# A change to a kernel

A Trainium2 kernel in raw Bass. Each change is traced through the code before it is run; then its result is given, and at the end why.

## The inputs

The reference program's inputs, by name, type and shape:

~~~text
L0_attn_x: float32 [2, 1024, 128]
L0_attn_Wq: float32 [128, 128]
L0_attn_bq: float32 [128]
L0_attn_Wk: float32 [128, 128]
L0_attn_bk: float32 [128]
L0_attn_Wv: float32 [128, 128]
L0_attn_bv: float32 [128]
L0_ffn_router_w: float32 [8, 128]
L0_ffn_w1: float32 [8, 128, 512]
L0_ffn_b1: float32 [8, 512]
L0_ffn_w2: float32 [8, 512, 128]
L0_ffn_b2: float32 [8, 128]
L0_c: float32 [2, 128]
L0_wmod: float32 [128, 768]
L1_attn_Wq: float32 [128, 1024]
L1_attn_Wk: float32 [128, 1024]
L1_attn_Wv: float32 [128, 1024]
L1_attn_Wo: float32 [1024, 128]
L1_attn_rel_emb: float32 [32, 16]
L1_ffn_wi: float32 [512, 128]
L1_ffn_bi: float32 [512]
L1_ffn_wo: float32 [128, 512]
L1_ffn_bo: float32 [128]
L1_ffn_lora_A: float32 [8, 16, 128]
L1_ffn_lora_B: float32 [8, 512, 16]
L1_ffn_gate_w: float32 [8, 128]
L1_ffn_gate_b: float32 [8]
L1_c: float32 [2, 128]
L1_wmod: float32 [128, 768]
~~~

## The kernel

This version passes the check below. Parts that the changes do not touch are left out, as marked.

~~~python
from contextlib import ExitStack
import numpy as np
import concourse.bass as bass
from concourse import mybir
F32 = mybir.dt.float32
F32R = mybir.dt.float32r
BF16 = mybir.dt.bfloat16
U32 = mybir.dt.uint32
I32 = mybir.dt.int32
ALU = mybir.AluOpType
ACT = mybir.ActivationFunctionType
AX = mybir.AxisListType
P = 128
B, S, D = 2, 1024, 128
TB = S // P
NT = B * TB
E = 8
F = 512
FC = F // P
N = B * S
CAP = -(-3 * N // (2 * E))
CT = CAP // P
# ... lines 23 to 32 left out
UNITS = PAIRS * B
TILES = UNITS * TB
GROUPS = TILES // 2
FILLS = TILES // 4
# ... lines 37 to 49 left out
def build(nc, rel_hot, L0_attn_x, L0_attn_Wq, L0_attn_bq, L0_attn_Wk, L0_attn_bk, L0_attn_Wv, L0_attn_bv,
# ... lines 51 to 54 left out
    with ExitStack() as ctx:
        ctx.enter_context(nc.allow_non_contiguous_dma(reason="small weight rearrangements"))
        def sb(name, shape, dt=F32):
# ... lines 58 to 60 left out
        slots_in = nc.dram_tensor("slots_in", (E * CAP + N, D), F32, kind="Internal").ap()
        slots_out = nc.dram_tensor("slots_out", (E * CAP, D), F32, kind="Internal").ap()
        bias_vec = nc.dram_tensor("bias_vec", (H, VEC), F32, kind="Internal")
        x = sb("x", [P, NT, D])
        with nc.sbuf_tensor("rows_mod", [P, NT, D], F32) as rows_mod:
            pass
        masked = sb("masked", [P, 2, 2, 512], F32R)
        with nc.sbuf_tensor("arena", [P, 8 * N], F32) as arena:
# ... lines 69 to 77 left out
        bst = sb("bst", [P, NT, 6])
        mv = sb("mv", [P, NT, 2])
# ... lines 80 to 100 left out
        st = sb("st", [P, 8, NT])
# ... lines 102 to 106 left out
        slotT = part(arena, 8192, E * CAP)
        slot_rows = part(arena, 11264, E * CAP).rearrange("p (t d) -> p t d", t=E * CT)
        wmod = [part(arena, 14336, 768), part(arena, 15104, 768)]
        siluT = part(arena, 15872, 4)
        before = part(arena, 15876, 64).bitcast(BF16)
        ones = part(arena, 15940, 64).bitcast(BF16)
        hot1b = part(arena, 16004, 68).bitcast(BF16).rearrange("p (t e) -> p t e", e=E)
        slot_s = part(arena, 16072, NT).bitcast(U32)
        slot_g = part(arena, 16088, NT).bitcast(U32)
        iota_n = part(arena, 16104, NT)
# ... lines 117 to 120 left out
        v0 = part(flat, 2 * N, N).rearrange("p (t d) -> p t d", t=NT)
# ... lines 122 to 137 left out
        tmp1 = tmp[:, 0:NT, :]
# ... lines 139 to 150 left out
        zero_rows = part(arena, 11264, E * CAP)
        SC = [ps("SC0", 2 * 512), ps("SC1", 2 * 512)]
        PTW = ps("PT", 2 * 512)
        PT = [PTW[:, 0:512], PTW[:, 512:1024]]
# ... lines 155 to 157 left out
        four = [PT[0], PT[1], CX[:, :], MI[:, :]]
        vec_banks = [PT[0], SC[0][:, 0:512], PT[1], SC[1][:, 0:512]]
        four_sc = [SC[0][:, 0:512], SC[0][:, 512:1024], SC[1][:, 0:512], SC[1][:, 512:1024]]
        sems = {}
        def ev(name):
            if name not in sems:
                sems[name] = ctx.enter_context(nc.semaphore("s_" + name))
            return sems[name]
# ... lines 166 to 176 left out
        def quarter(k):
            return slice(4 * k, 4 * k + 4)
        def batches_until(n, b):
            return 2 * n + b + (1 if (n, b) < (2, 0) else 0)
        def tiles(b):
            return slice(b * TB, (b + 1) * TB)
        fills0 = [(kind, b, half) for b in range(B) for half in range(2) for kind in "qkv"]
        fill_banks = [PT[0], PT[1], four_sc[3], CX[:, :], MI[:, :], four_sc[1],
                      PT[1], four_sc[1], four_sc[3], four_sc[2], PT[1], four_sc[1]]
        order0 = list(range(TB)) + list(range(NT - 1, TB - 1, -1))
        issued0 = (0, 1, 3, 4, 2, 5, 6, 7, 8, 9, 10, 11)
        def width0(i):
            return (order0[i] % TB + 1) * P
        def scores_bank0(i):
            return SC[(i + 1) % 2]
        def load_strips(sp, p):
            sp.dma_start(strips[:, p % 2, :, :],
                         bass.AP(bias_vec, p * (2 * VEC), [[1, P], [VEC, 2], [1, STRIP]])).then_inc(ev("strips%d" % (p % 2)), 16)
        def load_weights(sp, p):
            for n, w in enumerate((L1_attn_Wq, L1_attn_Wk, L1_attn_Wv)):
                sp.dma_start(wpair[:, p % 2, n, :], w[:, bass.ts(p, P)]).then_inc(ev("ld_pair"), 16)
# ... lines 198 to 205 stand in the diff
            return (first_chunks, second_chunks, chunks)[min(u, 2)][c]
        turn_slots = (0, 1, 3, 5)
        chunk_at = {(u - 1) * TB + i: (u, c) for u in range(1, UNITS) for c, i in enumerate(slots_of(u))}
        def middle(n):
            u, i = n // TB, n % TB
            if n in chunk_at:
                return ("chunk",) + chunk_at[n]
            if u == UNITS - 1 and i in turn_slots:
                return "turn", turn_slots.index(i), 0
            return "none", 0, 0
        def chunks_until(n):
            return 6 + sum(1 for i in chunk_at if i <= n)
        def turns_until(n):
            return sum(1 for i in turn_slots if (UNITS - 1) * TB + i <= n)
        def rows_bank(n, k):
            if n == 3 and k >= 2:
                return (MI[:, :], PT[1])[k - 2]
            if n == 2 and k >= 2:
                return MI[:, :]
            if n == 0:
                return four_sc[(0, 1, 1, 3)[k]]
            if n == 1:
                return four_sc[(3, 1, 0, 2)[k]]
            return four_sc[k]
# ... lines 230 to 299 left out
        def pe_scores(pe, n):
            u, i = n // TB, n % TB
            if n == 0:
                pe.wait_ge(ev("low_out"), 3)
            elif n == TB // 2 or i == 0 or (u == 1 and i == TB // 2):
                pe.wait_ge(ev("low_out"), 4 * u + (3 if (u, i) == (1, 0) else 4))
            if n == 0:
                pe.wait_ge(ev("hT_ready"), 10)
            else:
                pe.wait_ge(ev("nmax_done"), 2 * n)
            for k in range(2):
                for m, (qp, kp) in enumerate(((0, 2), (0, 3), (1, 2))):
                    for hd in range(2):
                        mine = slice(hd * DK, hd * DK + DK)
                        ins = pe.matmul(SC[hd][:, k * CK:(k + 1) * CK], qk[u % 2][mine, qp, i * P:(i + 1) * P],
                                        qk[u % 2][mine, kp, k * CK:(k + 1) * CK], start=(m == 0), stop=(m == 2))
                        if k == 1 and m == 2:
                            ins.then_inc(ev("scores"), 1)
        def pe_turn(pe, n, hd):
            if n == 0 and hd == 0:
                pe.wait_ge(ev("high_out"), 6)
                pe.wait_ge(ev("low_out"), 4)
            pe.wait_ge(ev("exp_done"), 2 * n + hd + 1)
            if hd == 0:
                if n >= 1:
                    pe.wait_ge(ev("ptB_out"), n)
                    pe.wait_ge(ev("ptB_half"), n)
            else:
                pe.wait_ge(ev("ptA_out"), n + 1)
            for t in range(TB):
                for r in range(2):
                    mine = slice(r * DK, r * DK + DK)
                    ins = pe.transpose(PT[r][:, t * DK:(t + 1) * DK], soft[mine, n % RING, hd, t * P:(t + 1) * P],
                                       ident[mine, mine])
                    if t == TB - 1:
                        ins.then_inc(ev("ptA_full" if hd == 0 else "ptB_full"), 1)
        def pe_values(pe, g, half):
            if half == 0:
                pe.wait_ge(ev("ptA_out"), 2 * g + 2)
                pe.wait_ge(ev("ptB_out"), 2 * g + 2)
                pe.wait_ge(ev("ptB_half"), 2 * g + 2)
                pe.wait_ge(ev("ctx_out"), g)
            else:
                pe.wait_ge(ev("woA_out"), g)
            vb = g // 4 % 2
            for t in range(4 * half, 4 * half + 4):
                for hd in range(2):
                    ins = pe.matmul(CX[hd * DK:(hd + 1) * DK, 0:2 * P], V1[:, vb, t, hd * DK:(hd + 1) * DK],
                                    PTs[:, g % 2, hd, t, :], start=(t == 0), stop=(t == TB - 1))
                    if half == 1 and t == TB - 1:
                        ins.then_inc(ev("pv_done"), 1)
        def pe_wo(pe, g):
            u = g // 4
            n = 2 * g + 4
            pe.wait_ge(ev("ctx_out"), g + 1)
            if g >= 1:
                pe.wait_ge(ev("woB_out"), g)
            pe.wait_ge(ev("high_out"), chunks_until(n))
            if turns_until(n):
                pe.wait_ge(ev("wT_ready"), turns_until(n))
            for t in range(2):
                for hd in range(2):
                    mine = slice(hd * DK, hd * DK + DK)
                    dst = CX[:, (2 + t) * P:(3 + t) * P] if hd == 0 else MI[:, t * P:(t + 1) * P]
                    ins = pe.matmul(dst, ctxs[mine, g % 4, t * P:(t + 1) * P], wog[mine, u % B, u // B, :],
                                    start=(hd == 1 or (g == GROUPS - 1 and t == 0)), stop=True, skip_group_check=True)
                    if t == 1:
                        ins.then_inc(ev("woA_full" if hd == 0 else "woB_full"), 1)
        def pe_weights(pe, j):
            n = (UNITS - 1) * TB + turn_slots[j]
            if j == 0:
                pe.wait_ge(ev("ld_ffn"), 16 * 9)
                pe.wait_ge(ev("high_out"), 6 * UNITS)
            else:
                pe.wait_ge(ev("wT_ready"), j)
            pe.wait_ge(ev("woB_out"), (n - 5) // 2 + 1)
            for w in range(4 * j, min(4 * j + 4, 13)):
# ... lines 377 to 384 stand in the diff
            if what == "chunk":
                pe_chunk(pe, a, c)
            elif what == "turn":
                pe_weights(pe, a)
            if 2 <= n < TILES + 2:
                pe_values(pe, (n - 2) // 2, n % 2)
            if 0 <= n < TILES:
                pe_turn(pe, n, 1)
            if n >= 4 and n % 2 == 0:
                pe_wo(pe, (n - 4) // 2)
        def turned_in(hd):
            return PTW[:, :].rearrange("p (r t q) -> p r t q", r=2, t=TB)
        def turned_out(n, hd):
            dst = PTs[:, n // 2 % 2, hd, :, (n % 2) * P:(n % 2 + 1) * P]
            return dst.rearrange("p t (r q) -> p r t q", r=2)
        def act_turned(act, n):
            act.wait_ge(ev("ptA_full"), 2 * n + 2)
            if n >= 4:
                act.wait_ge(ev("pv_done"), n // 2 - 1)
            act.copy(turned_out(n, 0), turned_in(0)).then_inc(ev("ptA_out"), 1)
        def act_turned_half(act, n):
            act.wait_ge(ev("ptB_full"), 2 * n + 2)
            if n >= 4:
                act.wait_ge(ev("pv_done"), n // 2 - 1)
            act.copy(turned_out(n, 1)[:, 1, :, :], PT[1][:, :].rearrange("p (t q) -> p t q", t=TB)).then_inc(ev("ptB_half"), 1)
        def act_exp(act, n, hd):
            j = 2 * (n % RING) + hd
            act.wait_ge(ev("nmax_done"), 2 * n + hd + 1)
            if n >= 8:
                act.wait_ge(ev("rinv_done"), (n - 8) // 2 + 1)
            act.activation(soft[:, n % RING, hd, :], soft[:, n % RING, hd, :], ACT.Exp, bias=nmax[:, j:j + 1],
                           scale=-1.0, accum_out=rsum[:, hd, n % 8:n % 8 + 1]).then_inc(ev("exp_done"), 1)
        def act_ctx(act, g):
            act.wait_ge(ev("pv_done"), 2 * g + 2)
            if g >= 4:
                act.wait_ge(ev("woA_full"), g - 3)
                act.wait_ge(ev("woB_full"), g - 3)
            act.copy(ctxs[:, g % 4, :], CX[:, 0:2 * P]).then_inc(ev("ctx_out"), 1)
# ... lines 423 to 430 stand in the diff
            elif what == "turn":
# ... lines 432 to 439 stand in the diff
                act_ctx(act, (n - 3) // 2)
        def dve_biased(dve, n, hd):
            u, i = n // TB, n % TB
            m, j = 2 * n + hd, 2 * (n % RING) + hd
            dve.wait_ge(ev("scores"), m + 1)
            if n % (B * TB) == 0:
                dve.wait_ge(ev("strips%d" % (u // B % 2)), 16 * (u // B // 2 + 1))
            if n >= RING:
                dve.wait_ge(ev("ptA_full" if hd == 0 else "ptB_full"), 2 * (n - RING) + 2)
            dve.tensor_tensor_reduce(soft[:, n % RING, hd, :], SC[hd][:, :], strips[:, u // B % 2, hd, i * P:i * P + S], 1.0, 3.4e38,
                                     ALU.add, ALU.min, nmax[:, j:j + 1]).then_inc(ev("nmax_done"), 1)
        def dve_turned(dve, n):
            dve.wait_ge(ev("ptB_full"), 2 * n + 2)
            if n >= 4:
                dve.wait_ge(ev("pv_done"), n // 2 - 1)
            dve.tensor_copy(turned_out(n, 1)[:, 0, :, :], PT[0][:, :].rearrange("p (t q) -> p t q", t=TB)).then_inc(ev("ptB_out"), 1)
        def dve_wo(dve, g):
            if g >= 2:
                dve.wait_ge(ev("x_added"), g - 1)
            dve.wait_ge(ev("rinv_done"), g + 1)
            for hd, bank in ((1, MI[:, 0:2 * P]), (0, CX[:, 2 * P:4 * P])):
                dve.wait_ge(ev("woA_full" if hd == 0 else "woB_full"), g + 1)
                dve.tensor_tensor(wo_out[:, g % 2, hd, :, :], bank.rearrange("p (t d) -> p t d", d=D),
                                  bc_rows(rinv[:, hd, 2 * g % 8:2 * g % 8 + 2], D),
                                  ALU.mult).then_inc(ev("woA_out" if hd == 0 else "woB_out"), 1)
# ... lines 465 to 473 stand in the diff
                if g >= 4:
                    dve.wait_ge(ev("woA_out"), g - 3)
                dve.reciprocal(rinv[:, :, 2 * g % 8:2 * g % 8 + 2], rsum[:, :, 2 * g % 8:2 * g % 8 + 2]).then_inc(ev("rinv_done"), 1)
            if 0 <= n < TILES:
                dve_turned(dve, n)
        def pool_add(pool, g):
            u = g // 4
            t0 = u % B * TB + 2 * (g % 4)
            pool.wait_ge(ev("woB_out"), g + 1)
            pool.tensor_tensor(x[:, t0:t0 + 2, :], x[:, t0:t0 + 2, :], wo_out[:, g % 2, 1, :, :], ALU.add).then_inc(ev("x_half"), 1)
            pool.wait_ge(ev("x_half"), g + 1)
            pool.wait_ge(ev("woA_out"), g + 1)
            pool.tensor_tensor(x[:, t0:t0 + 2, :], x[:, t0:t0 + 2, :], wo_out[:, g % 2, 0, :, :], ALU.add).then_inc(ev("x_added"), 1)
        def pool_slot(pool, n):
            if n >= 5 and n % 2 == 1:
                pool_add(pool, (n - 5) // 2)
            what, a, c = middle(n)
# ... lines 491 to 494 left out
        def _(sp):
            sp.dma_start(x[:, tiles(0), :], L0_attn_x[0].rearrange("(t p) d -> p t d", p=P)).then_inc(ev("ld_x0"), 16)
# ... lines 497 to 501 left out
            sp.dma_start(rows[C_C + 2:C_C + 4, :], L1_c).then_inc(ev("ld_rows"), 16)
            sp.dma_start(rows[C_RW:C_RW + E, :], L0_ffn_router_w).then_inc(ev("ld_rows"), 16)
            sp.dma_start(rows[C_GW:C_GW + E, :], L1_ffn_gate_w).then_inc(ev("ld_rows"), 16)
            for n, w in enumerate((L0_attn_Wq, L0_attn_Wk, L0_attn_Wv)):
                sp.dma_start(w0raw[:, n, :], w).then_inc(ev("ld_w0"), 16)
            sp.dma_start(wmod[0], L0_wmod).then_inc(ev("ld_wmod"), 16)
            sp.dma_start(x[:, tiles(1), :], L0_attn_x[1].rearrange("(t p) d -> p t d", p=P)).then_inc(ev("ld_x1"), 16)
            sp.dma_start(bvb, L0_attn_bv.unsqueeze(0).to_broadcast([P, D])).then_inc(ev("ld_bv"), 16)
            sp.dma_start(woall[:, :, :], L1_attn_Wo.rearrange("(a p) d -> p a d", p=P)).then_inc(ev("ld_wo"), 16)
            sp.dma_start(hot_sb, rel_hot).then_inc(ev("ld_rel"), 16)
            sp.dma_start(rel_sb, L1_attn_rel_emb).then_inc(ev("ld_rel"), 16)
            sp.dma_start(wmod[1], L1_wmod).then_inc(ev("ld_wmod1"), 16)
            sp.dma_start(w1, L0_ffn_w1.rearrange("e d f -> d e f")).then_inc(ev("ld_w1"), 16)
            sp.dma_start(w2, L0_ffn_w2.rearrange("e (c f) d -> f e c d", c=FC)).then_inc(ev("ld_w2"), 16)
            sp.dma_start(b2b, L0_ffn_b2.unsqueeze(0).to_broadcast([P, E, D])).then_inc(ev("ld_b2"), 16)
            sp.wait_ge(ev("zeros"), 1)
            sp.dma_start(slots_in[0:E * CAP, :].rearrange("(p r) d -> p (r d)", p=P), zero_rows).then_inc(ev("slots_zeroed"), 16)
            load_weights(sp, 0)
# ... lines 520 to 533 stand in the diff
                             slot_rows[:, e * CT:(e + 1) * CT, :]).then_inc(ev("slots_stored"), 16)
            for p in range(1, PAIRS):
                if p >= 2:
                    sp.wait_ge(ev("proj_full"), 24 * (p - 1))
                load_weights(sp, p)
                sp.wait_ge(ev("nmax_done"), 2 * B * TB * p)
                if p + 1 < PAIRS:
                    load_strips(sp, p + 1)
            sp.dma_start(raw[:, WI:WI + FC, :], L1_ffn_wi.rearrange("(c p) d -> p c d", p=P)).then_inc(ev("ld_ffn"), 16)
            sp.dma_start(raw[:, LA, :], L1_ffn_lora_A.rearrange("e r d -> (e r) d")).then_inc(ev("ld_ffn"), 16)
            sp.dma_start(raw[:, WO:WO + FC, :], L1_ffn_wo.rearrange("d (c f) -> d c f", c=FC)).then_inc(ev("ld_ffn"), 16)
            for c in range(FC):
                sp.dma_start(raw[:, LB + c, :].rearrange("f (e r) -> f e r", e=E),
                             L1_ffn_lora_B[:, c * P:(c + 1) * P, :].rearrange("e f r -> f e r")).then_inc(ev("ld_ffn"), 16)
            sp.dma_start(bob, L1_ffn_bo.unsqueeze(0).to_broadcast([P, D])).then_inc(ev("ld_ffn"), 16)
            sp.dma_start(gbb, L1_ffn_gate_b.unsqueeze(0).to_broadcast([P, E])).then_inc(ev("ld_ffn"), 16)
            for k in range(4):
                sp.wait_ge(ev("y_ready"), k + 1)
# ... lines 552 to 557 left out
        def _(pool):
# ... lines 559 to 576 left out
            pool.iota(iota_n, [[P, NT]], base=E * CAP, channel_multiplier=1,
                      allow_small_or_imprecise_dtypes=True).then_inc(ev("consts"), 1)
            pool.iota(iota_c, [[CAP, E]], base=0, channel_multiplier=0,
# ... lines 580 to 602 left out
            def scatter(b):
                pool.wait_ge(ev("slot_numbers"), b + 1)
                for t in range(b * TB, b * TB + TB):
                    pool.indirect_dma_start(slots_in, bass.IndirectOffsetOnAxis(ap=slot_s[:, t:t + 1], axis=0),
                                            rows_mod[:, t, :], None).then_inc(ev("scattered"), 16)
# ... lines 608 to 617 left out
            inverse_roots(tiles(0))
            pool.wait_ge(ev("h_ready"), 6)
            link(pool.tensor_tensor(rows_mod[:, tiles(0), :], rows0[:, tiles(0), :], bc_tiles(mod[:, 0, 0, 2, :], TB), ALU.mult))
            link(pool.tensor_tensor(rows_mod[:, tiles(0), :], rows_mod[:, tiles(0), :], bc_tiles(mod[:, 0, 0, 1, :], TB), ALU.add))
# ... lines 622 to 640 left out
            for q in (2, 3):
                rows_in = tmp1[:, quarter(q), :]
                pool.wait_ge(ev("gathered%d" % q), 16 * 4)
                link(pool.tensor_tensor(rows_in, rows_in, bc_rows(st[:, 7, quarter(q)], D), ALU.mult))
                link(pool.tensor_tensor(rows_in, rows_in, bc_tiles(mod[:, 0, 1, 3, :], 4), ALU.mult))
                pool.tensor_tensor(x[:, quarter(q), :], x[:, quarter(q), :], rows_in, ALU.add).then_inc(ev("x_gathered"), 1)
            pool.wait_ge(ev("var_ready"), batches_until(2, 1))
            inverse_roots(tiles(1))
# ... lines 649 to 667 left out
            for n in range(-2, TILES + 4):
                pool_slot(pool, n)
                if n == TILES - 4:
                    pool.wait_ge(ev("var_ready"), batches_until(3, 0))
                    inverse_roots(tiles(0))
                if n == TILES - 2:
                    split_weights()
                if n == TILES - 1:
                    split_rows(0)
                if n == TILES + 1:
# ... lines 678 to 682 left out
        def _(act):
# ... lines 684 to 689 left out
            def norm_out(n, batches=(0, 1), halves=(0, 1)):
                layer, m = n // 2, 2 * (n % 2)
                if n == 0:
                    act.wait_ge(ev("modc_ready"), 2)
                if n == 2:
                    act.wait_ge(ev("modc_ready"), 4)
                for k in [2 * b + half for b in batches for half in halves]:
                    act.wait_ge(ev("h_turned"), 4 * n + k + 1)
                    dst = hT[:, k * 512:(k + 1) * 512]
                    if n == 2:
                        dst = bass.AP(hT, reversed_block(k) * 512 + 511, [[N, P], [-1, 512]])
                    act.activation(dst, rows_bank(n, k), ACT.Identity,
                                   scale=modc[:, layer, m + 1, k // 2:k // 2 + 1],
                                   bias=modc[:, layer, m, k // 2:k // 2 + 1]).then_inc(ev("hT_ready"), 1)
            def mod_out(layer):
                for b in range(B):
                    act.wait_ge(ev("mod_full"), 2 * layer + b + 1)
                    act.copy(mod[:, layer, b, :, :].rearrange("p m d -> p (m d)"),
                             four_sc[(2, 3, 1, 3)[2 * layer + b]]).then_inc(ev("mod_copied"), 1)
# ... lines 709 to 731 left out
            norm_out(0, (0,), (0,))
            mod_out(0)
            norm_out(0, (0,), (1,))
            act.wait_ge(ev("bq_scaled"), 1)
            fills_out(0)
            exp0(0)
            exp0(1)
            exp0(2)
            turned0(0)
            exp0(3)
            turned0(1)
            turned0(2)
            norm_out(0, (1,))
            fills_out(1)
            for i in range(4, NT + 2):
                if i < NT:
                    exp0(i)
                if i >= 5:
# ... lines 750 to 765 stand in the diff
            mod_out(1)
            for e in range(E):
                for c in range(FC):
                    act.wait_ge(ev("hidden_full"), e * FC + c + 1)
                    if e >= 2:
                        act.wait_ge(ev("expert_full"), e - 1)
                    act.activation(gelu[:, e % 2, c, 0:CAP], four_sc[c][:, 0:CAP], ACT.Gelu,
                                   bias=cols[:, e * FC + c:e * FC + c + 1]).then_inc(ev("gelu_out"), 1)
            for k in range(2):
                act.wait_ge(ev("var_quarter"), k + 1)
                act.activation(st[:, 3, quarter(k)], st[:, 2, quarter(k)], ACT.Sqrt).then_inc(ev("root_quarter"), 1)
                if k == 0:
                    norm_out(2, (0,), (0,))
            act.activation(rsum[:, 1, 7:8], ident[:, 0:1], ACT.Exp)
            for c in range(3):
                act_chunk(act, 0, c)
            norm_out(2, (0,), (1,))
            for c in range(3, 6):
# ... lines 784 to 812 stand in the diff
            act_turned_half(act, TILES - 1)
            act_ctx(act, GROUPS - 2)
            def router_exp(step, some):
                act.wait_ge(ev("logits_shifted"), step + 1)
                act.activation(routers[1][:, 1, some, :], routers[1][:, 0, some, :], ACT.Exp).then_inc(ev("router_exp"), 1)
            def low_out(k):
                act.wait_ge(ev("low_full"), k + 1)
                if k >= 1:
                    act.wait_ge(ev("masked"), 2 * k)
                act.copy(lowrank[:, 0, :], MI[:, :]).then_inc(ev("low_ready"), 1)
            def relu_out(k, j):
                for c in range(FC):
                    n = k * 8 + j * FC + c
                    act.wait_ge(ev("inter_full"), n + 1)
                    if k >= 1 and j == 0 and c == 0:
                        act.wait_ge(ev("y_full"), k)
                    act.activation(act_r[:, j, c, :], four_sc[n % 4], ACT.Relu,
                                   bias=cols[:, C_BI + c:C_BI + c + 1]).then_inc(ev("relu_out"), 1)
            router_exp(2, tiles(0))
# ... lines 832 to 837 left out
            norm_out(3, (1,))
            relu_out(1, 1)
            router_exp(3, tiles(1))
# ... lines 841 to 845 left out
        def _(dve):
# ... lines 847 to 852 left out
            def norm_variance(n, b):
# ... lines 854 to 856 left out
                ts(st[:, 2, tiles(b)], mv[:, tiles(b), 1], EPS, None, ALU.add).then_inc(ev("var_ready"), 1)
# ... lines 858 to 875 left out
            def rows_out(some, h=h):
                for t in range(some.start, some.stop):
                    ins = ts(h[:, t, :], x[:, t, :], mv[:, t, 0:1], st[:, 5, t:t + 1], ALU.subtract, ALU.mult)
                    if t % 4 == 3:
                        ins.then_inc(ev("h_ready"), 1)
# ... lines 881 to 921 left out
            inverse_roots(tiles(0))
            mod_columns(0)
            rows_out(quarter(0), rows0)
            rows_out(quarter(1), rows0)
            norm_stats(0, (1,))
            dve.wait_ge(ev("var_ready"), 2)
            inverse_roots(tiles(1))
            dve.wait_ge(ev("consts"), 8)
            ts(base_b, iota_c, 1.0 / P, None, ALU.mult).then_inc(ev("base_ready"), 1)
            def router_choice(b):
                some = tiles(b)
                lg = router_logits((PT[1], MI)[b], TB)
# ... lines 934 to 944 left out
                link(ts(st[:, 5, some], st[:, 5, some], float(CAP - 1), None, ALU.add))
            def slot_places(b):
                some = tiles(b)
                ranks = ((PT[1][:, 64:128], CX[:, 0:64])[b]).rearrange("p (t e) -> p t e", e=E)
# ... lines 949 to 956 left out
            def slot_weights(b):
                some = tiles(b)
# ... lines 959 to 967 left out
            rows_out(quarter(2), rows0)
            biased0(3)
            rows_out(quarter(3), rows0)
# ... lines 971 to 976 left out
            for i in range(4, NT):
# ... lines 978 to 984 left out
                if i == 12:
                    dve.wait_ge(ev("inverse_ready"), 1)
                    rows_out(tiles(0), rows0)
            stats0(NT - 4)
            router_choice(0)
            added0(NT - 3)
            stats0(NT - 3)
            added0(NT - 2)
            stats0(NT - 2)
            slot_places(0)
            added0(NT - 1)
            stats0(NT - 1)
            dve.wait_ge(ev("var_ready"), batches_until(1, 1))
            inverse_roots(tiles(1))
            rows_out(tiles(1), rows0)
            dve.wait_ge(ev("h_ready"), 8)
            dve.wait_ge(ev("mod0_ready"), 1)
            link(tt(rows_mod[:, tiles(1), :], rows0[:, tiles(1), :], bc_tiles(mod[:, 0, 1, 2, :], TB), ALU.mult))
            tt(rows_mod[:, tiles(1), :], rows_mod[:, tiles(1), :], bc_tiles(mod[:, 0, 1, 1, :], TB), ALU.add).then_inc(ev("rows_mod_ready"), 1)
# ... lines 1004 to 1049 left out
            def slots_out_of_bank(e):
                dve.wait_ge(ev("slots_turned"), e + 1)
                dve.tensor_copy(slotT[:, e * CAP:(e + 1) * CAP], (CX, MI)[e % 2][:, 0:CAP]).then_inc(ev("slotT_ready"), 1)
            for e in range(2):
                slots_out_of_bank(e)
            for e in range(E):
# ... lines 1056 to 1058 left out
                tt(slot_rows[:, e * CT:(e + 1) * CT, :], PT[e % 2][:, 0:CAP].rearrange("p (t d) -> p t d", d=D),
                   bc_tiles(b2b[:, e, :], CT), ALU.add).then_inc(ev("expert_out"), 1)
            def gathered(q):
# ... lines 1062 to 1066 left out
                link(tt(x[:, quarter(q), :], x[:, quarter(q), :], tmp1[:, quarter(q), :], ALU.add))
# ... lines 1068 to 1070 left out
            def quarter_variance(q):
                for t in range(4 * q, 4 * q + 4):
                    ins = dve.bn_aggr(mv[:, t, :], bst[:, t, :])
                link(ins)
                ts(st[:, 2, quarter(q)], mv[:, quarter(q), 1], EPS, None, ALU.add).then_inc(ev("var_quarter"), 1)
                dve.wait_ge(ev("var_quarter"), q + 1)
            def quarter_rows(q):
                dve.wait_ge(ev("root_quarter"), q + 1)
                norm_scaled(quarter(q))
            gathered(0)
            quarter_variance(0)
            quarter_rows(0)
            gathered(1)
            quarter_variance(1)
            quarter_rows(1)
            for c in range(2):
                dve_chunk(dve, 0, c)
            for c in range(3, 5):
                dve_chunk(dve, 0, c)
            def stats_gathered(q):
                dve.wait_ge(ev("x_gathered"), q - 1)
# ... lines 1092 to 1118 stand in the diff
                                    routers[1][:, 2 + j, 4 * k:4 * k + 4, :].unsqueeze(3).to_broadcast([P, 4, E, R])).then_inc(ev("hot_wide"), 1)
            def low_masked(k):
                dve.wait_ge(ev("low_ready"), k + 1)
                tt(lowrank[:, 1, :], MI[:, :], lowrank[:, 0, :].bitcast(F32), ALU.subtract).then_inc(ev("low_split"), 1)
                dve.wait_ge(ev("low_split"), k + 1)
                for j in range(2):
                    dve.wait_ge(ev("mask_full"), 2 * k + j + 1)
                    if k >= 1:
                        dve.wait_ge(ev("inter_full"), 8 * k)
                    tt(masked[:, j, 0, :], PT[j][:, :], lowrank[:, 0, :].bitcast(F32), ALU.mult)
                    tt(masked[:, j, 1, :], PT[j][:, :], lowrank[:, 1, :].bitcast(F32), ALU.mult).then_inc(ev("masked"), 1)
            def hidden_sums(k):
                for c in range(FC):
                    dve.wait_ge(ev("relu_out"), 8 * k + FC + c + 1)
                    tt(act_r[:, 0, c, :], act_r[:, 0, c, :], act_r[:, 1, c, :], ALU.add).then_inc(ev("hidden_sum"), 1)
            def x_biased(k):
                dve.wait_ge(ev("wo_gated"), k // 2 + 1)
                for t in range(4 * k, 4 * k + 4):
# ... lines 1137 to 1146 left out
            for n in range(4, TILES + 4):
                dve_slot(dve, n)
                if n == TILES - 5:
# ... lines 1150 to 1152 left out
                if n == TILES - 4:
# ... lines 1154 to 1157 left out
                if n == TILES - 3:
                    dve.wait_ge(ev("inverse_ready"), 3)
                    rows_out(tiles(0))
                if n == TILES - 1:
                    router_shift(2, tiles(0), router_logits(SC[1], TB))
                if n == TILES + 1:
                    router_probs(2, tiles(0))
                    router_choices(tiles(0))
                    spread(0)
                if n == TILES + 2:
# ... lines 1168 to 1173 left out
            inverse_roots(tiles(1))
            rows_out(tiles(1))
# ... lines 1176 to 1178 left out
            router_shift(3, tiles(1), router_logits(MI, TB))
            router_probs(3, tiles(1))
            router_choices(tiles(1))
# ... lines 1182 to 1194 left out
        def _(pe):
            mm = pe.matmul
            def keep_clock(bank, n):
                for _ in range(n):
                    mm(bank[:, 0:P], ident[:, :], ident[:, :], start=True, stop=True)
            pe.wait_ge(ev("consts"), 1)
            keep_clock(PT[0], 6)
            pe.wait_ge(ev("ld_rows"), 16 * 8)
            pe.transpose(MI[:, 0:NROWS], rows[0:NROWS, :], ident[0:NROWS, 0:NROWS]).then_inc(ev("rows_turned"), 1)
            keep_clock(PT[0], 3)
# ... lines 1205 to 1213 left out
            def mod_vectors(layer):
                for b in range(B):
                    mm(four_sc[(2, 3, 1, 3)[2 * layer + b]], siluT[:, 2 * layer + b:2 * layer + b + 1].to_broadcast([P, P]),
# ... lines 1217 to 1220 left out
            def turn_rows(n, k):
                pe.wait_ge(ev("h_ready"), 4 * n + k + 1)
                rows_in = rows0 if n < 2 else h
                for t in range(4):
                    ins = pe.transpose(rows_bank(n, k)[:, t * P:(t + 1) * P], rows_in[:, 4 * k + t, :], ident[:, :])
                ins.then_inc(ev("h_turned"), 1)
            keep_clock(PT[0], 4)
            pe.wait_ge(ev("w0T_ready"), 1)
            turn_rows(0, 0)
            mod_vectors(0)
            turn_rows(0, 1)
# ... lines 1232 to 1291 left out
            def logits0(b):
                bank = (PT[1], MI)[b]
                pe.wait_ge(ev("hT_ready"), 4 + 2 * b + 2)
                if b == 0:
                    pe.wait_ge(ev("pt0_out"), 12)
                for t in range(TB):
                    at = (b * TB + t) * P
                    ins = mm(bank[:, t * E:(t + 1) * E], hT[:, at:at + P], cols[:, C_RW:C_RW + E], start=True, stop=True)
                ins.then_inc(ev("logits_full"), 1)
            def ranks0(b):
                bank = (PT[1][:, 64:128], CX[:, 0:64])[b]
# ... lines 1303 to 1306 left out
                else:
                    pe.wait_ge(ev("att0_out"), NT)
# ... lines 1309 to 1329 left out
            pe.wait_ge(ev("v0_out"), 2)
            turn_rows(0, 2)
            turn_rows(0, 3)
            context0(1)
            for f in range(6, 12):
                fill(f)
            for i in range(4, NT + 3):
                if i < NT:
                    scores0(i)
                if 5 <= i < NT + 2:
                    turn0(i - 2)
                if i >= 5:
                    context0(i - 3)
                if i == 13:
                    turn_rows(1, 0)
                    turn_rows(1, 1)
                if i == 15:
# ... lines 1347 to 1363 stand in the diff
            bias_columns(3)
            pe.wait_ge(ev("ld_wmod1"), 16)
            pe.wait_ge(ev("hot_ready"), 2)
            pe.wait_ge(ev("logits_shifted"), 2)
            mod_columns(1)
            mod_vectors(1)
            pe.wait_ge(ev("vec_ready"), 1)
            keep_clock(PT[0], 30)
            pe.wait_ge(ev("scattered"), 16 * NT)
            pe.wait_ge(ev("slot_numbers"), 2)
            pe.wait_ge(ev("modc_ready"), 4)
            def turn_slots(e):
                pe.wait_ge(ev("slots_loaded%d" % e), 16)
                if e >= 2:
                    pe.wait_ge(ev("slotT_ready"), e - 1)
                for t in range(CT):
                    ins = pe.transpose((CX, MI)[e % 2][:, t * P:(t + 1) * P], slot_rows[:, e * CT + t, :], ident[:, :])
# ... lines 1381 to 1386 left out
            pe.wait_ge(ev("vec_ready"), 4)
            for e in range(E + 1):
                if e < E:
                    pe.wait_ge(ev("slotT_ready"), e + 1)
                    for c in range(FC):
                        if e >= 1:
                            pe.wait_ge(ev("gelu_out"), (e - 1) * FC + c + 1)
                        mm(four_sc[c][:, 0:CAP], w1[:, e, c * P:(c + 1) * P], slotT[:, e * CAP:(e + 1) * CAP],
# ... lines 1395 to 1397 left out
                if e >= 1:
                    d = e - 1
                    pe.wait_ge(ev("gelu_out"), d * FC + FC)
                    if d >= 2:
                        pe.wait_ge(ev("expert_out"), d - 1)
                    for t in range(CT):
                        for c in range(FC):
                            ins = mm(PT[d % 2][:, t * P:(t + 1) * P], gelu[:, d % 2, c, t * P:(t + 1) * P], w2[:, d, c, :],
                                     start=(c == 0), stop=(c == FC - 1))
                    ins.then_inc(ev("expert_full"), 1)
            pe.wait_ge(ev("gelu_out"), E * FC)
            pe.wait_ge(ev("gathered0"), 16 * 4)
            turn_rows(2, 0)
            pe.wait_ge(ev("hT_ready"), 9)
            for c in range(3):
                pe_chunk(pe, 0, c)
            turn_rows(2, 1)
            pe.wait_ge(ev("hT_ready"), 10)
            pe_chunk(pe, 0, 3)
            pe_chunk(pe, 0, 4)
# ... lines 1418 to 1444 stand in the diff
            def router_logits(b, bank):
                pe.wait_ge(ev("hT_ready"), 12 + 2 * b + 2)
                for t in range(TB):
                    at = (b * TB + t) * P
                    ins = mm(bank[:, t * E:(t + 1) * E], hT[:, at:at + P], cols[:, C_GW:C_GW + E], start=True, stop=True)
                ins.then_inc(ev("logits_full"), 1)
            def base(k):
                pe.wait_ge(ev("ffn_h_split"), k + 1)
                for c in range(FC):
                    if k >= 1:
                        pe.wait_ge(ev("relu_out"), 8 * k - 3 + c)
                    elif c == 2:
                        pe.wait_ge(ev("logits_shifted"), 3)
                    for n, (wp, hp) in enumerate(passes):
                        mm(four_sc[c], w_parts[:, 0, wp, c * P:(c + 1) * P], h_ffn[hp][:, k * 512:(k + 1) * 512],
                           start=(n == 0), stop=False, skip_group_check=True)
            def low(k):
# ... lines 1462 to 1466 left out
            def masks(k):
                for j in range(2):
# ... lines 1469 to 1471 left out
                    for t in range(4):
                        ins = pe.transpose(PT[j][:, t * P:(t + 1) * P], hot_wide[:, j, t, :], ident[:, :])
                    ins.then_inc(ev("mask_full"), 1)
            def lora(k, j):
                for c in range(FC):
# ... lines 1477 to 1480 left out
                    for m, (wp, hp) in enumerate(passes):
                        ins = mm(four_sc[c], w_parts[:, 1, wp, c * P:(c + 1) * P], masked[:, j, hp, :],
# ... lines 1483 to 1498 left out
            pe_slot(pe, TILES)
# ... lines 1500 to 1503 left out
            pe_slot(pe, TILES + 1)
            masks(0)
            pe.wait_ge(ev("low_split"), 1)
            pe_slot(pe, TILES + 2)
# ... lines 1508 to 1517 left out
            turn_rows(3, 2)
            pe.wait_ge(ev("masked"), 4)
            turn_rows(3, 3)
# ... lines 1521 to 1554 left out
~~~

## The check

Each version is built for the chip and then run in the instruction-level simulator with its race detector on. The run must end, and the outputs must be finite and agree with the reference within bounds. A version can fail by a data race, a semaphore race, a deadlock, NaN or inf, wrong values, a read of memory that it has not written, or a refusal by the build. The simulator fills memory that was never written with NaN and refuses most reads of bytes that still belong to an earlier tile.

## Change 1, to the kernel above

~~~diff
--- before.py
+++ after.py
@@ -198,8 +198,8 @@
         chunks = [("q", 0), ("k", 0), ("q", 1), ("k", 1), ("v", 0), ("v", 1)]
         first_chunks = [("q", 0), ("k", 1), ("v", 1), ("k", 0), ("q", 1), ("v", 0)]
         chunk_slots = (0, 1, 2, 3, 5, 7)
-        second_chunks = [("q", 0), ("k", 0), ("k", 1), ("q", 1), ("v", 0), ("v", 1)]
-        second_slots, third_slots = (3, 4, 5, 6, 7, 8), (1, 2, 3, 4, 5, 7)
+        second_chunks = [("q", 0), ("k", 1), ("k", 0), ("q", 1), ("v", 0), ("v", 1)]
+        second_slots, third_slots = (4, 5, 6, 7, 8, 9), (2, 3, 4, 5, 6, 7)
         def slots_of(u):
             return {1: second_slots, 2: third_slots}.get(u, chunk_slots)
         def chunk_of(u, c):
@@ -377,8 +377,8 @@
                 ins = pe.transpose(MI[:, (w % 4) * P:(w % 4 + 1) * P], raw[:, w, :], ident[:, :])
             ins.then_inc(ev("ffn_turned"), 1)
         def pe_slot(pe, n):
-            if n + 2 < TILES:
-                pe_scores(pe, n + 2)
+            if n + 1 < TILES:
+                pe_scores(pe, n + 1)
             if 0 <= n < TILES:
                 pe_turn(pe, n, 0)
             what, a, c = middle(n)
@@ -423,8 +423,8 @@
         def act_slot(act, n):
             if 0 <= n < TILES:
                 act_turned(act, n)
-            if n + 2 < TILES:
-                act_exp(act, n + 2, 0)
+            if n + 1 < TILES:
+                act_exp(act, n + 1, 0)
             what, a, c = middle(n)
             if what == "chunk":
                 act_chunk(act, a, c)
@@ -432,8 +432,8 @@
                 act.wait_ge(ev("ffn_turned"), a + 1)
                 w = min(4, 13 - 4 * a)
                 act.copy(wT[:, 4 * a:4 * a + w, :].rearrange("p w d -> p (w d)"), MI[:, 0:w * P]).then_inc(ev("wT_ready"), 1)
-            if n + 2 < TILES:
-                act_exp(act, n + 2, 1)
+            if n + 1 < TILES:
+                act_exp(act, n + 1, 1)
             if 0 <= n < TILES:
                 act_turned_half(act, n)
             if n >= 3 and n % 2 == 1:
@@ -465,9 +465,9 @@
         def dve_slot(dve, n):
             if n >= 5 and n % 2 == 1:
                 dve_wo(dve, (n - 5) // 2)
-            if n + 2 < TILES:
-                dve_biased(dve, n + 2, 0)
-                dve_biased(dve, n + 2, 1)
+            if n + 1 < TILES:
+                dve_biased(dve, n + 1, 0)
+                dve_biased(dve, n + 1, 1)
             if n >= 4 and n % 2 == 0:
                 g = (n - 4) // 2
                 dve.wait_ge(ev("exp_done"), 4 * g + 4)
@@ -520,14 +520,14 @@
             sp.wait_ge(ev("vec_ready"), 4)
             sp.dma_start(bias_vec.ap(), vec_sb).then_inc(ev("vec_stored"), 16)
             sp.wait_ge(ev("vec_stored"), 16)
+            sp.wait_ge(ev("scattered"), 16 * NT)
+            for e in range(E):
+                sp.dma_start(slot_rows[:, e * CT:(e + 1) * CT, :],
+                             slots_in[e * CAP:(e + 1) * CAP, :].rearrange("(t p) d -> p t d", p=P)).then_inc(ev("slots_loaded%d" % e), 16)
             sp.wait_ge(ev("pv0"), NT)
             sp.wait_ge(ev("scores0"), NT)
             load_strips(sp, 0)
             load_strips(sp, 1)
-            sp.wait_ge(ev("scattered"), 16 * NT)
-            for e in range(E):
-                sp.dma_start(slot_rows[:, e * CT:(e + 1) * CT, :],
-                             slots_in[e * CAP:(e + 1) * CAP, :].rearrange("(t p) d -> p t d", p=P)).then_inc(ev("slots_loaded%d" % e), 16)
             for e in range(E):
                 sp.wait_ge(ev("expert_out"), e + 1)
                 sp.dma_start(slots_out[e * CAP:(e + 1) * CAP, :].rearrange("(t p) d -> p t d", p=P),
@@ -750,16 +750,16 @@
                     turned0(i - 2)
                 if i == 14:
                     norm_out(1, (0,))
-            norm_out(1, (1,))
             def vec_out(k):
                 act.wait_ge(ev("vec_full"), k + 1)
                 act.mul(vec_sb[:, k * 512:(k + 1) * 512], vec_banks[k][0:H, :], -1.0).then_inc(ev("vec_ready"), 1)
             def exp_logits0(b):
                 act.wait_ge(ev("logits_shifted"), b + 1)
                 act.activation(rt[:, 3, tiles(b), :], rt[:, 0, tiles(b), :], ACT.Exp).then_inc(ev("router_exp"), 1)
-            exp_logits0(0)
             vec_out(0)
             vec_out(1)
+            norm_out(1, (1,))
+            exp_logits0(0)
             exp_logits0(1)
             vec_out(2)
             vec_out(3)
@@ -784,29 +784,24 @@
                 act_chunk(act, 0, c)
             act_exp(act, 0, 0)
             act_exp(act, 0, 1)
-            act_turned(act, 0)
-            act_exp(act, 1, 0)
-            act_turned_half(act, 0)
-            act_exp(act, 1, 1)
-            act_turned(act, 1)
-            act_turned_half(act, 1)
-            act_exp(act, 2, 0)
-            act_exp(act, 2, 1)
-            act_turned(act, 2)
-            act_exp(act, 3, 0)
-            act_turned_half(act, 2)
-            act_exp(act, 3, 1)
+            for n in range(3):
+                act_turned(act, n)
+                act_exp(act, n + 1, 0)
+                act_turned_half(act, n)
+                act_exp(act, n + 1, 1)
             act_turned(act, 3)
             act_exp(act, 4, 0)
             norm_out(2, (1,), (0,))
+            act_turned_half(act, 3)
             act_exp(act, 4, 1)
             act_ctx(act, 0)
+            act_turned(act, 4)
             norm_out(2, (1,), (1,))
-            act_turned_half(act, 3)
             act_exp(act, 5, 0)
             act_chunk(act, 1, 0)
+            act_turned_half(act, 4)
             act_exp(act, 5, 1)
-            for n in range(4, TILES - 1):
+            for n in range(5, TILES - 1):
                 act_slot(act, n)
             act_turned(act, TILES - 1)
             norm_out(3, (0,))
@@ -1092,27 +1087,17 @@
                 for t in range(4 * q, 4 * q + 4):
                     ins = dve.bn_stats(bst[:, t, :], x[:, t, :])
                 link(ins)
-            dve_biased(dve, 0, 0)
-            dve_biased(dve, 0, 1)
-            dve_biased(dve, 1, 0)
-            dve_biased(dve, 1, 1)
-            dve_turned(dve, 0)
+            dve_slot(dve, -1)
+            dve_slot(dve, 0)
             stats_gathered(2)
-            dve_biased(dve, 2, 0)
-            dve_biased(dve, 2, 1)
-            dve_turned(dve, 1)
+            dve_slot(dve, 1)
             stats_gathered(3)
             norm_variance(2, 1)
-            dve_biased(dve, 3, 0)
-            dve_biased(dve, 3, 1)
-            dve_turned(dve, 2)
+            dve_slot(dve, 2)
             dve.wait_ge(ev("inverse_ready"), 2)
-            rows_out(tiles(1))
-            dve_biased(dve, 4, 0)
-            dve_biased(dve, 4, 1)
-            dve_biased(dve, 5, 0)
-            dve_biased(dve, 5, 1)
-            dve_turned(dve, 3)
+            rows_out(quarter(2))
+            dve_slot(dve, 3)
+            rows_out(quarter(3))
             def spread(k):
                 for j in range(2):
                     dve.tensor_copy(hot_wide[:, j, :, :].rearrange("p t (e r) -> p t e r", e=E),
@@ -1347,17 +1332,18 @@
                     logits0(0)
                 if i == 17:
                     ranks0(0)
-            keep_clock(PT[0], 14)
-            turn_rows(1, 2)
-            keep_clock(PT[0], 2)
-            turn_rows(1, 3)
-            keep_clock(PT[0], 3)
-            logits0(1)
-            pe.wait_ge(ev("ld_rel"), 32)
             def bias_columns(k):
                 mm(vec_banks[k][0:H, :], rel_sb, hot_sb[:, k * 512:(k + 1) * 512], start=True, stop=True).then_inc(ev("vec_full"), 1)
+            pe.wait_ge(ev("ld_rel"), 32)
             bias_columns(0)
             bias_columns(1)
+            keep_clock(four_sc[3], 16)
+            pe.wait_ge(ev("vec_ready"), 2)
+            turn_rows(1, 2)
+            keep_clock(four_sc[3], 5)
+            turn_rows(1, 3)
+            keep_clock(four_sc[3], 6)
+            logits0(1)
             ranks0(1)
             pe.wait_ge(ev("slot_numbers"), 1)
             bias_columns(2)
@@ -1418,27 +1404,24 @@
             pe_scores(pe, 0)
             pe_chunk(pe, 0, 5)
             pe.wait_ge(ev("wog_ready"), 2)
-            pe_scores(pe, 1)
-            pe_turn(pe, 0, 0)
-            pe_turn(pe, 0, 1)
-            pe_scores(pe, 2)
-            pe_turn(pe, 1, 0)
-            pe_turn(pe, 1, 1)
-            pe_scores(pe, 3)
-            pe_turn(pe, 2, 0)
-            pe_values(pe, 0, 0)
-            pe_turn(pe, 2, 1)
+            for n in range(3):
+                pe_slot(pe, n)
             pe_scores(pe, 4)
             pe_turn(pe, 3, 0)
             pe_values(pe, 0, 1)
             turn_rows(2, 2)
+            pe_turn(pe, 3, 1)
             pe_scores(pe, 5)
+            pe_turn(pe, 4, 0)
             pe.wait_ge(ev("hT_ready"), 11)
             turn_rows(2, 3)
-            pe_turn(pe, 3, 1)
+            pe_values(pe, 1, 0)
             pe_chunk(pe, 1, 0)
-            for n in range(4, TILES - 1):
+            pe_turn(pe, 4, 1)
+            pe_wo(pe, 0)
+            for n in range(5, TILES - 1):
                 pe_slot(pe, n)
+            pe.wait_ge(ev("nmax_done"), 2 * TILES)
             turn_rows(3, 0)
             turn_rows(3, 1)
             pe_slot(pe, TILES - 1)
~~~

### Trace

1. Hunks in order.
- Chunk tables: `second_chunks` becomes q0,k1,k0,q1,v0,v1; `second_slots` 4..9; `third_slots` 2..7.
- `pe_slot`, `act_slot`, `dve_slot`: scores, exp and biased lead by one tile instead of two (SC0, SC1, `soft`, `nmax`).
- SP: the `scattered` wait and `slots_loaded` DMAs move ahead of the `pv0`/`scores0` waits and strip loads.
- ACT, layer 0 tail: `vec_out(0)`, `vec_out(1)` move before `norm_out(1, (1,))`.
- ACT, DVE, PE: the prologues of tiles 0..4 are rewritten.
- PE, layer 0 tail: `bias_columns(0/1)` move up, `keep_clock` moves to `four_sc[3]`, and a `vec_ready` 2 wait is added.
- PE end: `nmax_done` 2*TILES wait before `turn_rows(3, 0)`.

2. Chunk tables. Keys are (u-1)*8+i: u=1 gives n=4..9, u=2 gives 10..15, u=3 gives 16,17,18,19,21,23, so no key collides. Does `pe_scores(8)`, now in slot 7, have its operands? It waits `low_out` 7. If only q and k chunks count there (four per unit), q0,k1,k0 sit in slots 4,5,6, before slot 7. n=12 waits 8; q1 is slot 7 and scores(12) is slot 11. n=16 waits 12; unit 2's q/k chunks are slots 10..13 and scores(16) is slot 15. All producers come earlier.

3. V1 has no direct wait in `pe_values`. Group 4 reads tiles 0..3 in slot 10 and 4..7 in slot 11. v0 is slot 8, v1 slot 9. `pe_wo(2)` in slot 8 waits `high_out` at chunks_until(8)=6+5=11, which covers v0. `pe_wo(3)`, at the end of slot 10, waits 6+7=13, covering v1 before slot 11. For overwriting V1[0], unit 2's v chunks are slots 14,15, and group 3's values finish in slot 9. The margin holds.

4. qk parity. Unit 2 writes qk[0] from slot 10; scores(7) was issued in slot 6. Unit 3 writes qk[1] from slot 16; scores(15) issues in slot 14. The bodies of the chunk functions are left out, so their own guards cannot be read.

5. Steady slot, can it cycle? Slot n of PE: scores(n+1) waits `nmax_done` 2n+2, given by biased(n) in DVE slot n-1. turn(n,0) waits `exp_done` 2n+1, `ptB_out` n, `ptB_half` n, all from slots n-1. turn(n,1) waits `ptA_out` n+1 from `act_turned(n)`, first in ACT slot n. ACT exp(n+1,0) needs biased(n+1), which needs scores(n+1), first in PE slot n. `act_ctx` at odd n needs values of the same PE slot, which stand before turn(n,1). dve_wo(g) in slot 2g+5 needs wo from PE slot 2g+4. No edge points forward.

6. Rings. exp(8) in ACT slot 7 waits `rinv_done` 1, made in DVE slot 4 from `exp_done` 4. biased(n) waits the full count of turn(n-RING), a larger distance than before. PTs: turn(4,0) stands after values(0,1) on PE. The Trainium skill's TensorE page says matmuls start and complete in program order, so `ptA_full` 10 implies group 0's reads ended although `pv_done` is only asked to be 1.

7. Prologue, PE: pe_slot(0..2) gives scores 1,2,3 and turns 0..2, with values(0,0) in slot 2. Then scores(4), turn(3,0), values(0,1), turn_rows(2,2), turn(3,1), scores(5), turn(4,0), `hT_ready` 11, turn_rows(2,3), values(1,0), chunk(1,0), turn(4,1), wo(0). The loop starts at 5 with scores(6): no tile is doubled or missed. chunk_at[4]=(1,0) matches the explicit chunk.

8. Prologue, ACT against PE: after turned(3) and exp(4,0), norm_out waits `h_turned` 11, from turn_rows(2,2), needing only `h_ready` 11. half(3) waits `ptB_full` 8 from turn(3,1), whose needs are `exp_done` 8 and `ptA_out` 4, both already given. turned(4) waits `ptA_full` 10: turn(4,0) needs `exp_done` 9, `ptB_half` 4 and `ptB_out` 4, also given. norm_out of block 3 waits `h_turned` 12; half(4) waits turn(4,1), needing `exp_done` 10 and `ptA_out` 5. Then exp(5,1), and act_slot(5) starts with exp(6). It drains.

9. Prologue, DVE: dve_slot(-1) does only biased(0). `rows_out(quarter(2))` raises `h_ready` to 11 before slot 3; quarter 3 follows dve_turned(3), which needs turn(3,1), and PE asks for 12 only after turn(4,0). MI is rewritten by turn_rows(2,3) only after `hT_ready` 11, the read of block 2. That pair is ordered.

10. CX accumulation. values(g+1,0) clears the bits of the bank with start, then wo(g) writes columns 256..511 with start=False and overwrites. In the hand-written slot 4, values(1,0) precedes wo(0). The same relation holds in pe_slot. The PSUM page's clearing rule is satisfied.

11. Layer 0 tail. Does bias_columns(0) hit a live PT[0]? The old line there was `keep_clock(PT[0], 14)`, a write to the same bank after all turn0/context0; the new writer has the same predecessors. bias_columns(1) writes four_sc[0]: scores0(15) used SC[0] with width 128, and turn0(15)/context0(15), earlier on PE, consume its exp. turn_rows(1,2) writes four_sc[0] too, now behind `vec_ready` 2, after ACT's read.

12. `keep_clock(four_sc[3], ...)`: rows_bank(1,0) is four_sc[3], read by norm_out(1,(0,)). logits0(0) waited `hT_ready` 6 earlier on PE, so that read is finished. Scores at i=12 and 14 have widths 512 and 256, inside four_sc[2]. While ACT reads four_sc[0] the clock matmuls are in another bank; the next reader of four_sc[3] is mod_out(1), after mod_vectors(1).

13. ACT order in the tail: vec_out(0/1) need only PE's loop end and `ld_rel` 32. norm_out(1,(1,)) still precedes exp_logits0(0), so no wait on DVE is reversed. vec_out(2) needs bias_columns(2), after `slot_numbers` 1, which does not depend on it. The address of `vec_sb` is not printed; ACT now writes it before DVE's last layer 0 work is known to be complete, so an alias there cannot be excluded.

14. SP: slot_rows shares columns 11264..14335 with zero_rows. `scattered` 16*NT follows `slot_numbers` 2 and `rows_mod_ready`, which follow the last attention row, so the moved loads still follow pv0 and scores0. Strips load later than before, and dve_biased waits `strips`. The expert stores do not feed the scatter, so SP is not in a cycle.

15. End: scores(TILES-1) is issued in slot TILES-2. turn_rows(3,0) writes SC0 and now waits `nmax_done` 2*TILES, given by DVE slot TILES-2. DVE's rows_out(tiles(0)) before it waits `inverse_ready` 3 from Pool at TILES-4, which needs nothing from later PE slots. ACT's turned(TILES-1) waits turn(TILES-1,0), after turn_rows, which asks nothing of ACT. All close.

16. Weighing: no certain fault appears. The riskiest new access is bias_columns(1) and turn_rows(1,2) sharing four_sc[0], closed by `pe.wait_ge(ev("vec_ready"), 2)`; next is SC0 at the end, closed by the `nmax_done` wait. What remains open is a possible alias of `vec_sb`, a data race if it exists. The forecast is a pass.

Verdict before the run: it passes the check (chance of passing: 77 in 100).

### Result

The version passed the check. It also gave the right result on a Trainium2 chip.

## Why change 1 passed

A near version failed with a data race:

~~~text
PsumBankConflict: PSUM bank conflict (core 0): PE WRITE(SC0) and the earlier DVE READ(SC0) both use PSUM bank 0, partitions 0-31, and nothing orders them: the earlier instruction is DVE instruction #1184 and engine PE is only synchronized with DVE instructions through #1179.
[cut]
~~~

From that version to this one:

~~~diff
--- before.py
+++ after.py
@@ -1422,4 +1422,5 @@
             for n in range(5, TILES - 1):
                 pe_slot(pe, n)
+            pe.wait_ge(ev("nmax_done"), 2 * TILES)
             turn_rows(3, 0)
             turn_rows(3, 1)
~~~

The place that the added line guards is SC0 after the last scores. `rows_bank(3, 0)` is `four_sc[0]`, the first half of SC0, and `turn_rows(3, 0)` itself waits only `h_ready` 4*3+0+1 = 13. DVE raises that count in `rows_out(tiles(0))`, run after `dve_slot` at `n == TILES - 3`.

With the lead of two, `dve_biased(TILES-1, 0)`, which reads `SC[0]`, sat inside `dve_slot(TILES-3)`, ahead of those rows, so 13 covered it. With the lead of one, the read moves to `dve_slot(TILES-2)`, behind them. PE's last score wait, `nmax_done` 2*(TILES-1), stops one tile short. `pe.wait_ge(ev("nmax_done"), 2 * TILES)` closes this, since both last biased reads increment it.

The near version differs by this line alone and fails with PE WRITE(SC0) against DVE READ(SC0) in bank 0. Its numbers fit: if waits are not numbered, #1179 is the row that gives 13, the four rows up to 14 follow, and #1184 is the first biased read, the only DVE read of SC0 between the row that gives 13 and the last increment of `nmax_done`. The rule is the message's, that accesses by two engines to the same 32-partition quadrant of one bank must be ordered; the skill page on PSUM adds that hardware does not arbitrate them.

The trace in hindsight. Step 15 decided it: scores(TILES-1) in slot TILES-2, its read in the DVE slot TILES-2, and the new wait. It did not show why `h_ready` no longer covers the read. Step 16 ranked this place second, behind `vec_ready`.

Step 8 is false in "act_slot(5) starts with exp(6)": `act_slot` begins with `act_turned(act, n)`, so turned(5) comes first; the drain still holds.

Step 4 rested on the left-out chunk bodies, step 13 on the unprinted address of `vec_sb`, and step 14 on `rows_mod_ready`, whose consumer is not printed. The run settles the race and deadlock doubts for the simulator. The chip's right result is a separate run.

To carry over. When a software-pipeline lead is shortened, check each later writer of a bank that relied on another semaphore from the reading engine: the last read may have moved behind that increment.
